# A change to a kernel

A Trainium2 kernel in raw Bass. Each change is traced through the code before it is run; then its result is given, and at the end why.

## The inputs

The reference program's inputs, by name, type and shape:

~~~text
x: float32 [16, 100, 512]
ctx_2048: float32 [16, 361, 512]
mask_BxS2_bk0: bool [16, 361]
g_xattn: float32 [1]
g_ffn: float32 [1]
L0_xattn_norm_w: float32 [512]
L0_xattn_wq: float32 [512, 512]
L0_xattn_wk: float32 [512, 512]
L0_xattn_wv: float32 [512, 512]
L0_xattn_wo: float32 [512, 512]
L0_xattn_wg: float32 [512, 512]
L0_ffn_gate_up_packed: int32 [2816, 64]
L0_ffn_gate_up_scales: float16 [4, 2816]
L0_ffn_down_packed: int32 [512, 176]
L0_ffn_down_scales: float16 [11, 512]
~~~

## The kernel

This version passes the check below. Parts that the changes do not touch are left out, as marked.

~~~python
from contextlib import ExitStack
import numpy as np
import concourse.bass as bass
from concourse import mybir
F32, F32R, BF16, F16 = mybir.dt.float32, mybir.dt.float32r, mybir.dt.bfloat16, mybir.dt.float16
I32, I16, U8 = mybir.dt.int32, mybir.dt.int16, mybir.dt.uint8
ALU = mybir.AluOpType
ACT = mybir.ActivationFunctionType
AXIS_X = mybir.AxisListType.X
B, L, D = 16, 100, 512
M = 361
HEADS, HD = 16, 32
KT = D // 128
NB = 4
GROUPS = B // NB
GT = NB * L
HG = 4
HPG = HEADS // HG
TAIL = 96
KC = NB * TAIL
CHUNK = 128
CHUNKS = KC // CHUNK
STEPS = HEADS
SEGMENTS = (((0, 96, 0), (96, 32, 1)), ((0, 64, 0), (64, 64, 1)), ((0, 32, 0), (32, 32, 1), (64, 64, 1)))
VW = HD + 2
HALF = D // 2
VALUES_SET = 2 + sum(len(rows) for rows in SEGMENTS)
FF = 1408
FT = FF // 128
TOKENS = B * L
TG = 320
# ... lines 32 to 35 left out
TILES_BESIDE = [[n for n, rows in enumerate(OTILES) if TG * (j - 1) < 128 * n + rows <= TG * j] for j in range(FGROUPS + 1)]
# ... lines 37 to 43 left out
def build(nc, x, ctx_tail, ctx_full, mask, mask_tail, g_xattn, g_ffn, norm_w, wq, wk, wv, wo, wg,
          packed, gu_scales, dn_scales, identity, shifts, x1_dram, gu_dram, dn_dram, out):
    es = ExitStack()
    with es:
        def sem(name):
            return es.enter_context(nc.semaphore(name))
        def sb(stack, name, shape, dt):
            return stack.enter_context(nc.sbuf_tensor(name, shape, dt))
        ident = sb(es, "ident", [128, 128], F32)
        shift = sb(es, "shift", [128, 1], I32)
        scale16 = sb(es, "scale16", [128, FT * 2 * KT], F16)
        scale32 = sb(es, "scale32", [128, FT, 2, KT], F32)
        normw = sb(es, "normw", [128, KT], F32)
        gates = sb(es, "gates", [128, 2], F32)
# ... lines 58 to 63 stand in the diff
        mv = sb(es, "mv", [128, 4, 2], F32)
        var = sb(es, "var", [128, 4], F32)
        rstd = sb(es, "rstd", [128, 4], F32)
        phase_a, phase_b, setup_a = ExitStack(), ExitStack(), ExitStack()
        W, raw = {}, {}
        def weight(name):
            hi = sb(phase_a, f"{name}_hi", [128, KT, D], F32R)
            with ExitStack() as arrival:
                raw[name] = sb(arrival, f"{name}_raw", [128, KT, D], F32)
            W[name] = [hi, sb(phase_a, f"{name}_lo", [128, KT, D], F32R)]
        weight("wv")
        ctx_raw = sb(phase_a, "ctx_raw", [128, KT, KC], F32)
        xn = sb(phase_a, "xn", [L, NB, D], F32)
        FIRST, OTHERS = slice(0, 128), slice(128, D)
        words = [sb(phase_a, f"words{s}", [128, D], I32) for s in range(2)]
        fp4 = sb(phase_a, "fp4", [128, D], I32)
        scale = sb(phase_a, "scale", [128, 2 * D], F16)
        scale_a = sb(phase_a, "scale_a", [128, 2 * D], F16)
        left = [sb(phase_a, f"left{s}", [128, 2 * D], F32R) for s in range(2)]
        weight("wq")
        weight("wk")
        ctxT = [sb(phase_a, f"ctxT_{half}", [128, KT, KC], F32R) for half in ("hi", "lo")]
        weight("wg")
# ... lines 87 to 93 stand in the diff
        nmax = sb(phase_a, "nmax", [L, 4, NB], F32)
        rinv = sb(phase_a, "rinv", [L, 4, NB], F32)
        probs = [sb(phase_a, f"probs{s}", [L, KC], F32) for s in range(2)]
        pT = [[sb(phase_a, f"pT{s}_{half}", [128, CHUNKS, L], F32R) for half in ("hi", "lo")] for s in range(2)]
        o = [sb(phase_a, f"o{s}", [L, NB, 128], F32) for s in range(2)]
        flags = sb(phase_a, "flags", [B, 2], F32)
        flagdiag = sb(phase_a, "flagdiag", [B, 2, B], BF16)
        weight("wo")
        xa = sb(phase_a, "xa", [L, 2, D], F32)
        maskall = sb(setup_a, "maskall", [B, M], U8)
# ... lines 104 to 109 stand in the diff
            for t in tiles:
                wgu[t] = sb(phase_b, f"wgu{t}", [128, KT, 256], F32R)
        def down_tiles(tiles):
            for c in tiles:
                wdn[c] = [sb(phase_b, f"wdn{c}_{half}", [128, D], F32R) for half in ("hi", "lo")]
        def hidden_tiles(tiles):
            for c in tiles:
                hT[c] = [sb(phase_b, f"hT{c}_{half}", [128, RING], F32R) for half in ("hi", "lo")]
        def turned_tiles(s):
            return [sb(phase_b, f"mT{s}_{half}", [128, KT, TG], F32R) for half in ("hi", "lo")]
# ... lines 120 to 147 left out
        bank = [es.enter_context(nc.psum_tensor(f"bank{i}", [128, 512], F32)) for i in range(8)]
        SC, PT, PV = bank[2:6], bank[6], bank[7]
# ... lines 150 to 155 left out
        s_w = {name: sem(f"{name}_loaded") for name in ("wq", "wk", "wv", "wg", "wo")}
# ... lines 157 to 165 left out
        s_pconst, s_vones = sem("pool_consts"), sem("value_blocks_set")
# ... lines 167 to 171 left out
        s_xa = [sem(f"residual_loaded{s}") for s in range(2)]
        s_pj, s_pjhi, s_pjlo = sem("projected"), sem("projection_hi"), sem("projection_lo")
        s_g, s_o = sem("gate_projected"), sem("out_projected")
# ... lines 175 to 180 stand in the diff
        f_pj, f_pjhi, f_pjlo = sem("full_projected"), sem("full_projection_hi"), sem("full_projection_lo")
        f_sc, f_max, f_exp = sem("full_scores_ready"), sem("full_max_ready"), sem("full_exp_done")
        f_pt, f_pthi, f_ptlo = sem("full_probsT_ready"), sem("full_probsT_hi"), sem("full_probsT_lo")
# ... lines 184 to 203 left out
        block = es.enter_context(nc.Block())
        HI, LO = 0, 1
# ... lines 206 to 209 left out
        FIRST_AT = {11: 0, 12: 1, 13: 2, 14: 3, 15: 4}
        AT_LAST = ("H", 5, "T3", 6, "O0", "O1", 7, "O2", "O3", 8, 9, 10)
        STATS_BESIDE, NORM_BESIDE, TURN_BESIDE = (0, 1, 2), (3, 4, 5), (5, 7, 9)
        STATS_BESIDE_0, NORM_BESIDE_0, TURN_BESIDE_0 = (2, 3, 4), (5, 6, 7), (7, 8, 9)
        def beside_tile(j, t, of_first, of_others):
            tiles = of_others if j else of_first
            return [m for m, at in enumerate(tiles) if at == t and j + 1 < FGROUPS]
# ... lines 217 to 241 left out
        PASSES = ((HI, HI), (HI, LO), (LO, HI))
# ... lines 243 to 294 left out
        def bank_of(c, name):
            return ({0: BANK_OF_FIRST, GROUPS - 1: BANK_OF_THIRD, GROUPS: BANK_OF_LAST}.get(c, BANK_OF) if isinstance(c, int) else BANK_OF)[name]
        def job_bank(c, name):
            return bank[bank_of(c, name)]
        def split_count(c, name):
            if isinstance(c, int) and c in (0, GROUPS):
# ... lines 301 to 305 left out
        def exists(c, name):
            return not isinstance(c, int) or (1 <= c if name in OF_LAST else 0 <= c < GROUPS)
        def before_in_bank(c, name, number):
            while True:
# ... lines 310 to 314 left out
                if isinstance(c, int) and c < 0:
# ... lines 316 to 319 left out
        def step_ahead(g, i):
            g, i = (g, i + AHEAD) if i + AHEAD < STEPS else (g + 1, i + AHEAD - STEPS)
            return [(g, i)] if not isinstance(g, int) or g < GROUPS else []
        def scores_at(g, i):
            if i % HPG != SCORES_AT:
                return []
            g, hg = (g, i // HPG + 1) if i // HPG + 1 < HG else (g + 1, 0)
            return [(g, hg)] if not isinstance(g, int) or g < GROUPS else []
        def last_step(g, i):
            return (g, i - 1) if i else (g - 1, STEPS - 1)
        def value_cols(name, vh, rows, blk):
            c, half = int(name[1]), "AB".index(name[0])
            cols = slice(HPG * 2 * VW * half, HPG * 2 * VW * (half + 1))
            return vb[vh][rows, c, blk, cols].rearrange("p (h w) -> p h w", w=VW)[:, :, 0:HD]
        def tails_do(engine):
            engine.wait_ge(s_setup, SETUP)
            return engine.value_load(tailsdo[0:1, 0:1], min_val=0, max_val=1)
        FULL_JOBS = [f"V{c}" for c in range(CHUNKS)] + ["X"] + [f"{k}{hg}" for hg in range(HG) for k in "KQT"]
# ... lines 338 to 343 stand in the diff
            sp.dma_start(gates[:, 0:1], g_xattn.unsqueeze(0).broadcast_to([128, 1])).then_inc(s_gates, 16)
            sp.dma_start(gates[:, 1:2], g_ffn.unsqueeze(0).broadcast_to([128, 1])).then_inc(s_gates, 16)
            sp.dma_start(maskall[:, :], mask).then_inc(s_mask, 16)
# ... lines 347 to 352 left out
            def load_tail_mask(g):
                sp.dma_start(mraw[:, :], mask_tail[bass.ds(g, 1), :].broadcast_to([128, KC])).then_inc(s_mraw, 16)
            def load_columns(name, w, cols, loaded):
                sp.dma_start(raw[name][:, :, cols], w.rearrange("(k p) n -> p k n", p=128)[:, :, cols]).then_inc(loaded, 16)
# ... lines 357 to 359 left out
            sp.dma_start(mraw[:, :], mask_tail[0:1, :].broadcast_to([128, KC])).then_inc(s_mraw, 16)
# ... lines 361 to 364 left out
            load_weight("wo", wo)
# ... lines 366 to 434 left out
            def full_loads(b):
                sp.dma_start(ctx_raw[:, :, 0:M], ctx_full[bass.ds(b, 1)].rearrange("o k p c -> p (o k) c")).then_inc(f_load, 16)
                sp.dma_start(xa[:, 0, :], x[bass.ds(b, 1)].rearrange("o t d -> (o t) d")).then_inc(f_load, 16)
                sp.dma_start(mraw[:, 0:M], mask[bass.ds(b, 1), :].broadcast_to([128, M])).then_inc(f_load, 16)
# ... lines 439 to 481 left out
            with sp.If(tails_do(sp)):
# ... lines 483 to 503 left out
                sp.wait_ge(s_sc, STEPS * GROUPS)
# ... lines 505 to 537 left out
                next_x1(2)
                sp.sem_inc(s_stored, 1)
                rest()
        @block.gpsimd
# ... lines 542 to 547 stand in the diff
                    wait_apart(pool, s_sc, STEPS * g)
                nc.gpsimd.tensor_scalar(mb[:, :], mraw[:, :], 1.0, MASKED, ALU.subtract, ALU.mult).then_inc(s_mb, 1)
            def ctx_lo(g, k):
                pool.wait_ge(s_ctxhi, KT * g + k + 1)
                nc.gpsimd.tensor_tensor(ctxT[LO][:, k, :], ctx_raw[:, k, :], ctxT[HI][:, k, :].bitcast(F32),
                                        ALU.subtract).then_inc(s_ctxlo, 1)
            def layer_pow(g, b):
# ... lines 555 to 561 stand in the diff
                    for b in NORM_AT.get(i, ()):
                        layer_pow(g + 1, b)
                    for k in CTX_AT.get(i, ()):
# ... lines 565 to 577 stand in the diff
                wait_apart(pool, s_vones, n + 2)
                nc.gpsimd.memset(vb[HI][first:first + count, c, blk, :].rearrange("p (h w) -> p h w", w=VW)[:, :, HD:HD + 1].bitcast(F32),
                                 1.0).then_inc(s_vones, 1)
            wait_apart(pool, s_vones, VALUES_SET)
            for k in range(KT):
                ctx_lo(0, k)
            mask_bias(0)
            for k in (0, 1):
                weight_lo("wv", k)
            for k in range(KT):
                pool.wait_ge(s_whole["wk"], k + 2)
                nc.gpsimd.tensor_tensor(W["wk"][LO][:, k, OTHERS], raw["wk"][:, k, OTHERS], W["wk"][HI][:, k, OTHERS].bitcast(F32), ALU.subtract)\
                  .then_inc(s_split["wk"], 1)
            for k in range(KT):
                weight_lo("wo", k)
            def ffn_rstd(j):
                pool.wait_ge(s_bln, 3 * j + 3)
                nc.gpsimd.tensor_tensor(rstd[:, 0:3], var[:, 0:3], halfpow[:, 0:3], ALU.pow).then_inc(s_bpow, 1)
            def hidden_lo(j, t):
                n = FT * j + t
                pool.wait_ge(s_hhi, n + 1)
                cols = ring(TG * j, TG)
                nc.gpsimd.tensor_tensor(hT[t][LO][:, cols], hidden[n % 2][:, :], hT[t][HI][:, cols].bitcast(F32), ALU.subtract)\
                  .then_inc(s_hlo, 1)
            def gate_sum(j, t):
# ... lines 603 to 605 left out
                nc.gpsimd.tensor_tensor(a[:, :], a[:, :], b[:, :], ALU.add).then_inc(s_gate_sum, 1)
            def up_sum(j, t):
# ... lines 608 to 610 left out
                nc.gpsimd.tensor_tensor(a[:, :], a[:, :], b[:, :], ALU.add).then_inc(s_up_sum, 1)
            def rms_tile(n):
                slot, rows = n % 2, OTILES[n]
                pool.wait_ge(s_ms, n + 1)
                nc.gpsimd.tensor_tensor(rrms[0:rows, slot:slot + 1], ms[0:rows, slot:slot + 1], halfpow[0:rows, 0:1], ALU.pow)\
                  .then_inc(s_rr, 1)
            def ffn_tile(j, t):
                for n in tiles_done(j, t):
                    rms_tile(n)
                gate_sum(j, t)
                for m in beside_tile(j, t, STATS_BESIDE_0, STATS_BESIDE):
                    if m == 2:
                        ffn_rstd(j + 1)
                if t:
                    hidden_lo(j, t - 1)
                elif j:
                    hidden_lo(j - 1, FT - 1)
                up_sum(j, t)
            def rest():
                for j in range(1, FGROUPS):
                    for t in range(FT):
                        ffn_tile(j, t)
                for n in tiles_done(FGROUPS, 0):
                    rms_tile(n)
                hidden_lo(FGROUPS - 1, FT - 1)
                for n in TILES_BESIDE[FGROUPS]:
                    rms_tile(n)
            with pool.If(tails_do(pool)):
                for i in range(LOOP_FROM):
                    step(0, i)
                with pool.Fori(0, GROUPS - 1) as g:
                    for i in range(LOOP_FROM, STEPS):
                        step(g, i)
                    for i in range(LOOP_FROM):
# ... lines 645 to 652 stand in the diff
                    pool.wait_ge(f_ln, 3 * b + 3)
                    nc.gpsimd.tensor_tensor(rstd[0:L, 0:1], var[0:L, 0:1], halfpow[0:L, 0:1], ALU.pow).then_inc(f_pow, 1)
                pool.wait_ge(f_pow, B)
                phase_barrier(pool)
                ffn_rstd(0)
                for t in range(FT):
                    ffn_tile(0, t)
                rest()
        @block.scalar
        def _(act):
            def weight_hi(name, k):
# ... lines 664 to 666 left out
                if name in ("wq", "wg"):
                    nc.scalar.activation(W[name][HI][:, k, :], src, ACT.Copy, scale=normw[:, k:k + 1]).then_inc(s_whole[name], 1)
                else:
                    nc.scalar.activation(W[name][HI][:, k, :], src, ACT.Copy).then_inc(s_whole[name], 1)
            def ctx_hi(g, k):
                if k == 0:
                    act.wait_ge(s_ctx, 16 * (g + 1))
                    if not isinstance(g, int) or g:
                        act.wait_ge(s_pj, split_count(g - 1, "K3"))
                nc.scalar.activation(ctxT[HI][:, k, :], ctx_raw[:, k, :], ACT.Copy).then_inc(s_ctxhi, 1)
            def job_hi(c, name):
                n = int(name[1])
                src = job_bank(c, name)
                if name[0] == "G":
                    act.wait_ge(s_g, NB * owner(c, name) + n + 1)
                    if not isinstance(owner(c, name), int) or owner(c, name):
# ... lines 683 to 686 left out
                if name[0] in "AB":
                    for first, count, blk in SEGMENTS[n]:
                        rows = slice(first, first + count)
                        last = nc.scalar.activation(value_cols(name, HI, rows, blk),
                                                    src[rows, 0:HALF].rearrange("p (h d) -> p h d", d=HD), ACT.Copy)
                elif name[0] == "X":
                    last = nc.scalar.activation(xT[HI][:, :, L * n:L * n + L],
                                                src[:, 0:KT * L].rearrange("p (k t) -> p k t", k=KT), ACT.Copy)
                elif name[0] == "Q":
                    last = nc.scalar.activation(qT[HI][:, :], src[:, 0:GT], ACT.Copy, scale=HD ** -0.5)
                elif name[0] == "K":
                    last = nc.scalar.activation(kT[HI][:, :], src[:, 0:KC], ACT.Copy)
                else:
                    last = nc.scalar.activation(oT[HI][:, n, :], src[:, 0:GT], ACT.Copy)
                last.then_inc(s_pjhi, 1)
            def exp_step(g, i):
                n = STEPS * g + i
                act.wait_ge(s_max, n + 1)
                if not isinstance(n, int) or n >= 2:
                    act.wait_ge(s_pt, n - 1)
                for b in range(NB):
                    cols = slice(TAIL * b, TAIL * b + TAIL)
                    last = nc.scalar.activation(probs[i % 2][:, cols], SC[i % HPG][0:L, cols], ACT.Exp, bias=nmax[:, i % 4, b:b + 1])
                last.then_inc(s_exp, 1)
            def probsT_hi(g, i):
                n = STEPS * g + i
                act.wait_ge(s_pt, n + 1)
                if not isinstance(n, int) or n >= 2:
# ... lines 715 to 722 stand in the diff
                    if job[1][0] != "O":
                        job_hi(*job)
                if last and i in TURNED_AT:
# ... lines 726 to 729 left out
                if last and i in FIRST_AT:
                    if i == min(FIRST_AT):
                        act.wait_ge(s_unit, 1)
                    ffn_tile(0, FIRST_AT[i])
# ... lines 734 to 740 left out
            for f in range(2):
                nc.scalar.activation(flagdiag[:, f, :], ident[0:B, 0:B], ACT.Copy, scale=flags[:, f:f + 1]).then_inc(s_setup, 1)
            act.wait_ge(s_normw, 16)
            def queries_hi(cols, loaded):
                act.wait_ge(loaded, 16)
                for k in range(KT):
                    nc.scalar.activation(W["wq"][HI][:, k, cols], raw["wq"][:, k, cols], ACT.Copy, scale=normw[:, k:k + 1])\
# ... lines 748 to 752 left out
            nc.scalar.activation(W["wk"][HI][:, :, FIRST], raw["wk"][:, :, FIRST], ACT.Copy).then_inc(s_whole["wk"], 1)
# ... lines 754 to 761 left out
            for k in range(KT):
                nc.scalar.activation(W["wk"][HI][:, k, OTHERS], raw["wk"][:, k, OTHERS], ACT.Copy).then_inc(s_whole["wk"], 1)
            def mT_hi(j, m):
                act.wait_ge(s_mt, 3 * j + m + 1)
                rows = ROWS[m]
                nc.scalar.activation(mT[j % 2][HI][:, :, 128 * m:128 * m + rows],
                                     turned(j, m)[:, 0:KT * rows].rearrange("p (k t) -> p k t", k=KT), ACT.Copy).then_inc(s_mthi, 1)
# ... lines 769 to 794 left out
            def hidden_hi(j, t):
# ... lines 796 to 799 left out
                nc.scalar.activation(hT[t][HI][:, ring(TG * j, TG)], hidden[n % 2][:, :], ACT.Copy).then_inc(s_hhi, 1)
# ... lines 801 to 807 left out
            def ffn_tile(j, t):
                for n in tiles_done(j, t):
                    square(n)
                for k in range(2):
                    scale_product(j, t, 0, k)
                scale_product(j, t, 1, 0)
                if t:
                    hidden_hi(j, t - 1)
                elif j:
                    hidden_hi(j - 1, FT - 1)
                scale_product(j, t, 1, 1)
                for m in beside_tile(j, t, TURN_BESIDE_0, TURN_BESIDE):
                    mT_hi(j + 1, m)
                tanh_gate(j, t)
            def rest():
                act.wait_ge(s_stored, 1)
                for j in range(1, FGROUPS):
                    for t in range(FT):
                        ffn_tile(j, t)
# ... lines 827 to 831 left out
            with act.If(tails_do(act)):
# ... lines 833 to 838 left out
                for i in range(LOOP_FROM):
                    step(0, i)
                    for name in ("wg", "wo") if i < KT else ():
                        weight_hi(name, i)
                with act.Fori(0, GROUPS - 1) as g:
                    for i in range(LOOP_FROM, STEPS):
                        step(g, i)
                    for i in range(LOOP_FROM):
                        step(g + 1, i)
# ... lines 848 to 854 stand in the diff
                rest()
            with act.Else():
                for name in ("wg", "wo"):
# ... lines 858 to 861 left out
                with act.Fori(0, B) as b:
                    act.wait_ge(f_load, 48 * b + 48)
                    for k in range(KT):
                        last = nc.scalar.activation(ctxT[HI][:, k, 0:M], ctx_raw[:, k, 0:M], ACT.Copy)
                    last.then_inc(f_ctxhi, 1)
                    for name in FULL_JOBS[0:CHUNKS + 1]:
                        full_hi(b, name)
                    for hg in range(HG):
                        full_hi(b, f"K{hg}")
                        full_hi(b, f"Q{hg}")
                        for h in range(HPG):
                            n = HEADS * b + HPG * hg + h
# ... lines 874 to 876 left out
                            nc.scalar.activation(pT[0][HI][:, :, :].rearrange("k c t -> k (c t)"), PT[:, 0:CHUNKS * L], ACT.Copy)\
                              .then_inc(f_pthi, 1)
                        full_hi(b, f"T{hg}")
# ... lines 880 to 886 left out
                for t in range(FT):
                    ffn_tile(0, t)
                rest()
        @block.vector
        def _(dve):
            dve.sem_inc(s_gated, NB)
            nc.vector.memset(mv[:, :, :], 0.0).then_inc(s_setup, 1)
            def weight_lo(name, k):
                dve.wait_ge(s_whole[name], k + 1)
                lo, hi = W[name][LO][:, k, :], W[name][HI][:, k, :].bitcast(F32)
                if name in ("wq", "wg"):
                    last = nc.vector.scalar_tensor_tensor(lo, raw[name][:, k, :], normw[:, k:k + 1], hi, ALU.mult, ALU.subtract)
                else:
                    last = nc.vector.tensor_tensor(lo, raw[name][:, k, :], hi, ALU.subtract)
                last.then_inc(s_split[name], 1)
            def job_lo(c, name):
# ... lines 903 to 905 left out
                if name[0] in "AB":
                    for first, count, blk in SEGMENTS[n]:
                        rows = slice(first, first + count)
                        last = nc.vector.tensor_tensor(value_cols(name, LO, rows, blk), src[rows, 0:HALF].rearrange("p (h d) -> p h d", d=HD),
                                                       value_cols(name, HI, rows, blk).bitcast(F32), ALU.subtract)
                elif name[0] == "X":
                    last = nc.vector.tensor_tensor(xT[LO][:, :, L * n:L * n + L], src[:, 0:KT * L].rearrange("p (k t) -> p k t", k=KT),
                                                   xT[HI][:, :, L * n:L * n + L].bitcast(F32), ALU.subtract)
                elif name[0] == "Q":
                    last = nc.vector.scalar_tensor_tensor(qT[LO][:, :], src[:, 0:GT], HD ** -0.5, qT[HI][:, :].bitcast(F32),
                                                          ALU.mult, ALU.subtract)
                elif name[0] == "K":
                    last = nc.vector.tensor_tensor(kT[LO][:, :], src[:, 0:KC], kT[HI][:, :].bitcast(F32), ALU.subtract)
                else:
                    last = nc.vector.tensor_tensor(oT[LO][:, n, :], src[:, 0:GT], oT[HI][:, n, :].bitcast(F32), ALU.subtract)
                last.then_inc(s_pjlo, 1)
            def layer_stats(g, b):
# ... lines 923 to 928 left out
                nc.vector.tensor_scalar(var[0:L, b:b + 1], mv[0:L, b, 1:2], 1.0 + RMS_EPS, LN_EPS * RMS_EPS, ALU.mult, ALU.add)\
                  .then_inc(s_ln, 1)
            def normalise(g, b):
                dve.wait_ge(s_pow, NB * g + b + 1)
                nc.vector.tensor_scalar(xn[:, b, :], xn[:, b, :], mv[0:L, b, 0:1], rstd[0:L, b:b + 1], ALU.subtract, ALU.mult)\
                  .then_inc(s_xn, 1)
            def row_max(g, i):
                dve.wait_ge(s_sc, STEPS * g + i + 1)
                nc.vector.tensor_reduce(nmax[:, i % 4, :], SC[i % HPG][0:L, 0:KC].rearrange("t (b k) -> t b k", b=NB),
                                        AXIS_X, ALU.max, negate=True).then_inc(s_max, 1)
            def probsT_lo(g, i):
                dve.wait_ge(s_pthi, STEPS * g + i + 1)
# ... lines 941 to 954 stand in the diff
                dve.wait_ge(s_o, n + 1)
                nc.vector.scalar_tensor_tensor(gate[b][:, :], gate[b][:, :], 1.0, job_bank(g + 1, f"O{b}")[0:L, :],
                                               ALU.add, ALU.mult).then_inc(s_gated, 1)
                dve.wait_ge(s_gated, NB + n + 1)
                dve.wait_ge(s_xa[b % 2], 32 * g + 16 * (b // 2 + 1))
                nc.vector.scalar_tensor_tensor(gate[b][:, :], gate[b][:, :], coef_a[0:L, bass.ds(n, 1)], xa[:, b % 2, :],
                                               ALU.mult, ALU.add).then_inc(s_x1, 1)
            def step(g, i, last=False, cycle=None):
                def dequant(place):
                    if cycle is not None:
                        for q, stage in DECODE_AT.get((i, place), ()):
                            decode(cycle, q, stage)
# ... lines 967 to 973 stand in the diff
                if not last:
                    for b in NORM_AT.get(i, ()):
                        layer_stats(g + 1, b)
# ... lines 977 to 994 left out
                if last and i in FIRST_AT:
                    ffn_tile(0, FIRST_AT[i])
# ... lines 997 to 1006 left out
            nc.vector.tensor_scalar(tailsdo[:, :], headmax[:, :], -1.0, 1.0, ALU.mult, ALU.add).then_inc(s_setup, 1)
            dve.wait_ge(s_tanh, 1)
            nc.vector.tensor_scalar(coef_a[0:L, :], FLAGS[0:L, 0:B], tanhs[0:L, 0:1], 0.5, ALU.mult, ALU.mult).then_inc(s_setup, 1)
            def queries_lo(cols, before):
                for k in range(KT):
                    dve.wait_ge(s_whole["wq"], before + k + 1)
                    nc.vector.scalar_tensor_tensor(W["wq"][LO][:, k, cols], raw["wq"][:, k, cols], normw[:, k:k + 1],
                                                   W["wq"][HI][:, k, cols].bitcast(F32), ALU.mult, ALU.subtract).then_inc(s_split["wq"], 1)
# ... lines 1015 to 1025 left out
            def decode(g, q, stage):
# ... lines 1027 to 1046 left out
                elif stage == 3:
# ... lines 1048 to 1050 left out
                    if down:
                        nc.vector.tensor_tensor(left[m % 2][:, :], code.bitcast(F16), scale_a[:, :], ALU.mult).then_inc(s_left, 1)
                    else:
                        nc.vector.tensor_copy(left[m % 2][:, :], code.bitcast(F16)).then_inc(s_left, 1)
                elif down:
# ... lines 1056 to 1058 left out
                    nc.vector.tensor_tensor(left[m % 2][:, :], code.bitcast(F16), scale[:, :], ALU.mult).then_inc(s_left, 1)
            def scales_cast():
                dve.wait_ge(s_shift, 16)
                dve.wait_ge(s_scales, 16)
                nc.vector.tensor_scalar(scale32[:, :, :, :].rearrange("p t i k -> p (t i k)"), scale16[:, :], FP4_UNIT, None,
                                        ALU.mult).then_inc(s_unit, 1)
            def ffn_stats(j, m):
# ... lines 1066 to 1077 left out
                nc.vector.tensor_scalar(var[:, 0:3], mv[:, 0:3, 1], LN_EPS, None, ALU.add).then_inc(s_bln, 1)
            def ffn_normalise(j, m):
# ... lines 1080 to 1082 left out
                for g in range(KT):
                    cols = slice(128 * g, 128 * g + 128)
# ... lines 1085 to 1094 left out
            def full_lo(b, name):
                dve.wait_ge(f_pjhi, full_count(b, name))
                n = int(name[1:] or 0)
                if name[0] == "V":
                    cols = [vb[half][:, n, 0, :].rearrange("p (h w) -> p h w", w=VW)[:, :, 0:HD] for half in (HI, LO)]
# ... lines 1100 to 1111 left out
            def scale_add(j, t, i, k):
# ... lines 1113 to 1116 left out
                nc.vector.scalar_tensor_tensor(onto, product_bank(j, t, i, k)[:, 0:TG], scale32[:, t, i, k:k + 1], onto,
                                               ALU.mult, ALU.add).then_inc(s_ed, 1)
# ... lines 1119 to 1125 left out
            def times_up(j, t):
# ... lines 1127 to 1129 left out
                nc.vector.tensor_tensor(hidden[n % 2][:, :], hidden[n % 2][:, :], part[n % 2][1][0][:, :], ALU.mult).then_inc(s_h, 1)
            def mean_square(n):
                slot, rows = n % 2, OTILES[n]
                dve.wait_ge(s_sq, n + 1)
                nc.vector.tensor_scalar(ms[0:rows, slot:slot + 1], ssq[0:rows, slot:slot + 1], 1.0 / D, RMS_EPS * (2 / FP4_UNIT) ** 2,
                                        ALU.mult, ALU.add).then_inc(s_ms, 1)
            def output_tile(n):
                slot, rows = n % 2, OTILES[n]
                dve.wait_ge(s_rr, n + 1)
                nc.vector.tensor_scalar(coef_y[0:rows, slot:slot + 1], rrms[0:rows, slot:slot + 1], tanhs[0:rows, 1:2], None,
                                        ALU.mult).then_inc(s_cy, 1)
                dve.wait_ge(s_cy, n + 1)
                dve.wait_ge(s_xr[slot], 16 * (n // 2 + 1))
                nc.vector.scalar_tensor_tensor(yo[slot][0:rows, :], bank[6 + slot][0:rows, :], coef_y[0:rows, slot:slot + 1],
                                               xr[slot][0:rows, :], ALU.mult, ALU.add).then_inc(s_yo, 1)
            def ffn_tile(j, t):
                for n in tiles_done(j, t):
                    mean_square(n)
                for k in (2, 3):
                    scale_add(j, t, 0, k)
                if t:
                    times_up(j, t - 1)
                elif j:
                    times_up(j - 1, FT - 1)
                for m in beside_tile(j, t, STATS_BESIDE_0, STATS_BESIDE):
                    ffn_stats(j + 1, m)
                for m in beside_tile(j, t, NORM_BESIDE_0, NORM_BESIDE):
                    ffn_normalise(j + 1, m)
                for k in (2, 3):
                    scale_add(j, t, 1, k)
                gated(j, t)
                for n in tiles_done(j, t):
                    output_tile(n)
                for m in beside_tile(j, t, TURN_BESIDE_0, TURN_BESIDE):
                    mT_lo(j + 1, m)
            def rest():
                for j in range(1, FGROUPS):
                    for t in range(FT):
                        ffn_tile(j, t)
# ... lines 1169 to 1176 left out
            with dve.If(tails_do(dve)):
# ... lines 1178 to 1180 left out
                for c in range(CHUNKS):
                    job_lo(0, f"A{c}")
                for i in range(LOOP_FROM):
                    step(0, i)
                    if i < KT:
                        weight_lo("wg", i)
                scales_cast()
                with dve.Fori(0, GROUPS - 1) as g:
                    for i in range(LOOP_FROM, STEPS):
                        step(g, i, cycle=g)
                    for i in range(LOOP_FROM):
                        step(g + 1, i, cycle=g)
                for i in range(LOOP_FROM, STEPS):
# ... lines 1194 to 1200 stand in the diff
                        ffn_tile(0, part_of)
                    else:
                        output(GROUPS - 1, int(part_of[1]))
                rest()
            with dve.Else():
                queries_lo(OTHERS, KT)
                for k in range(KT):
                    weight_lo("wg", k)
# ... lines 1209 to 1211 left out
                for half in range(2):
                    nc.vector.memset(ctxT[half][:, :, M:KC].bitcast(F32), 0.0).then_inc(f_ctx, 1)
                for c in range(CHUNKS):
                    nc.vector.memset(vb[HI][:, c, 0, :].rearrange("p (h w) -> p h w", w=VW)[:, :, HD:HD + 1].bitcast(F32), 1.0)\
                      .then_inc(f_ctx, 1)
                nc.vector.memset(mb[:, M:KC], -MASKED).then_inc(f_bias, 1)
                with dve.Fori(0, B) as b:
                    dve.wait_ge(f_load, 48 * b + 48)
                    nc.vector.tensor_scalar(mb[:, 0:M], mraw[:, 0:M], 1.0, MASKED, ALU.subtract, ALU.mult).then_inc(f_bias, 1)
# ... lines 1221 to 1224 left out
                    nc.vector.tensor_scalar(var[0:L, 0:1], mv[0:L, 0, 1:2], 1.0 + RMS_EPS, LN_EPS * RMS_EPS, ALU.mult, ALU.add)\
                      .then_inc(f_ln, 1)
                    dve.wait_ge(f_pow, b + 1)
                    nc.vector.tensor_scalar(xn[:, 0, :], xa[:, 0, :], mv[0:L, 0, 0:1], rstd[0:L, 0:1], ALU.subtract, ALU.mult)\
                      .then_inc(f_xn, 1)
                    dve.wait_ge(f_ctxhi, b + 1)
                    for k in range(KT):
                        last = nc.vector.tensor_tensor(ctxT[LO][:, k, 0:M], ctx_raw[:, k, 0:M], ctxT[HI][:, k, 0:M].bitcast(F32),
                                                       ALU.subtract)
                    last.then_inc(f_ctx, 1)
                    for name in FULL_JOBS[0:CHUNKS + 1]:
                        full_lo(b, name)
                    for hg in range(HG):
                        full_lo(b, f"K{hg}")
                        full_lo(b, f"Q{hg}")
                        for h in range(HPG):
                            n = HEADS * b + HPG * hg + h
# ... lines 1242 to 1244 left out
                            nc.vector.tensor_tensor(pT[0][LO][:, :, :].rearrange("k c t -> k (c t)"), PT[:, 0:CHUNKS * L],
# ... lines 1246 to 1248 left out
                            nc.vector.reciprocal(rinv[:, h, 0:1], PV[0:L, HD:HD + 1]).then_inc(f_inv, 1)
# ... lines 1250 to 1258 left out
                    nc.vector.scalar_tensor_tensor(xa[:, 0, :], gate[1][:, :], coef_a[0:L, bass.ds(b, 1)], xa[:, 0, :],
                                                   ALU.mult, ALU.add).then_inc(f_x1, 1)
# ... lines 1261 to 1277 left out
        def _(pe):
            def open_bank(c, name, number):
# ... lines 1280 to 1284 left out
                if other[0] == "S":
                    pe.wait_ge(s_exp, STEPS * owner(c, other) + HPG * n + number - 1)
# ... lines 1287 to 1292 left out
            def job(c, name):
# ... lines 1294 to 1296 left out
                if name[0] in "AB":
                    cols = slice(HALF * "AB".index(name[0]), HALF * "AB".index(name[0]) + HALF)
# ... lines 1299 to 1318 left out
                elif name[0] == "T":
                    pe.wait_ge(s_on, STEPS * owner(c, name) + HPG * n + HPG)
# ... lines 1321 to 1326 left out
                else:
                    pe.wait_ge(s_pjhi, split_count(c, "T3"))
                    for k in range(KT):
                        for half in (HI, LO):
                            nc.tensor.matmul(dst[0:L, :], oT[HI][:, k, L * n:L * n + L], W["wo"][half][:, k, :],
                                             start=k == 0 and half == HI, stop=False)
                    pe.wait_ge(s_pjlo, split_count(c, "T3"))
                    for k in range(KT):
                        last = nc.tensor.matmul(dst[0:L, :], oT[LO][:, k, L * n:L * n + L], W["wo"][HI][:, k, :],
# ... lines 1336 to 1339 left out
            def scores(g, hg):
                n = STEPS * g + HPG * hg
                behind = max(f"K{hg}", f"Q{hg}", key=order(g).index)
                if hg == 0:
                    pe.wait_ge(s_mb, g + 1)
                for h in range(HPG):
                    open_bank(g + 1 if f"S{hg}" in OF_LAST else g, f"S{hg}", 2 + h)
                    nc.tensor.matmul(SC[h][0:L, 0:KC], ones[HD * h:HD * h + 1, :], mb[HD * h:HD * h + 1, :], start=True, stop=False)
                pe.wait_ge(s_pjhi, split_count(g, behind))
                for p, (qh, kh) in enumerate(PASSES):
                    if p == 1:
                        pe.wait_ge(s_pjlo, split_count(g, behind))
                    for b in range(NB):
                        keys = slice(TAIL * b, TAIL * b + TAIL)
                        for h in range(HPG):
                            rows = slice(HD * h, HD * h + HD)
# ... lines 1356 to 1360 left out
            def transpose_probs(g, i):
                n = STEPS * g + i
                pe.wait_ge(s_exp, n + 1)
                if not isinstance(n, int) or n:
                    pe.wait_ge(s_ptlo, n)
                for c in range(CHUNKS):
                    last = nc.tensor.transpose(PT[:, L * c:L * c + L], probs[i % 2][:, CHUNK * c:CHUNK * c + CHUNK], ident[0:L, 0:L])
                last.then_inc(s_pt, 1)
            def attend(g, i):
                n = STEPS * g + i
                pe.wait_ge(s_ptlo, n + 1)
# ... lines 1372 to 1382 stand in the diff
                if not isinstance(g, int) or g or i:
                    attend(*last_step(g, i))
                for ahead in scores_at(g, i):
                    scores(*ahead)
                if isinstance(g, int) and (g, i) == (0, 5):
# ... lines 1388 to 1390 left out
                if isinstance(g, int) and (g, i) == (0, 0):
# ... lines 1392 to 1396 left out
                if last and i in FIRST_AT:
                    ffn_tile(0, FIRST_AT[i], True)
            pe.wait_ge(s_pconst, 2)
# ... lines 1400 to 1420 left out
            def open_bank_of(n, p, beside_attention):
# ... lines 1422 to 1431 left out
                elif beside_attention:
                    pe.wait_ge(s_exp, STEPS * GROUPS - HPG + PRODUCT_BANK[n, p] - 1)
            def full_job(b, name):
                n = int(name[1:] or 0)
                if name == FULL_JOBS[0]:
                    pe.wait_ge(f_ctx, b + 3 + CHUNKS)
# ... lines 1438 to 1452 left out
                else:
                    pe.wait_ge(f_on, HEADS * b + HPG * n + HPG)
# ... lines 1455 to 1467 left out
            def down(n, c):
                rows, slot = OTILES[n], n % 2
                cols = ring(128 * n, rows)
# ... lines 1471 to 1479 left out
            def ffn_tile(j, t, beside_attention=False):
                for m in beside_tile(j, t, TURN_BESIDE_0, TURN_BESIDE):
                    if (j, m) == (0, 2):
                        pe.wait_ge(s_gated, NB * (GROUPS + 1))
                    transpose_tile(j + 1, m)
                chunks = chunks_beside(j, t)
                products(j, t, 0, beside_attention)
                for n, c in chunks[:1]:
                    down(n, c)
                products(j, t, 1, beside_attention)
                for n, c in chunks[1:]:
                    down(n, c)
# ... lines 1492 to 1498 left out
            with pe.If(tails_do(pe)):
# ... lines 1500 to 1508 left out
                pe.wait_ge(s_split["wo"], KT)
# ... lines 1510 to 1524 left out
            with pe.Else():
# ... lines 1526 to 1528 left out
                with pe.Fori(0, B) as b:
# ... lines 1530 to 1532 left out
                    for hg in range(HG):
                        full_job(b, f"K{hg}")
                        full_job(b, f"Q{hg}")
                        pe.wait_ge(f_pjlo, full_count(b, f"Q{hg}"))
# ... lines 1537 to 1556 left out
                        full_job(b, f"T{hg}")
                    pe.wait_ge(f_pjlo, full_count(b, f"T{HG - 1}"))
                    product(FJ[0:L, :], lambda a, k: xT[a][:, k, 0:L], lambda a, k: W["wg"][a][:, k, :], KT).then_inc(f_g, 1)
                    product(FO[0:L, :], lambda a, k: oT[a][:, k, 0:L], lambda a, k: W["wo"][a][:, k, :], KT).then_inc(f_o, 1)
# ... lines 1561 to 1563 left out
                for t in range(FT):
                    ffn_tile(0, t)
                rest()
INPUTS = ("x", "ctx_tail", "ctx_full", "mask", "mask_tail", "g_xattn", "g_ffn", "norm_w", "wq", "wk", "wv", "wo", "wg",
# ... lines 1568 to 1573 left out
def lay_out(inputs):
# ... lines 1575 to 1581 left out
    def interleave(w):
        both = [hidden_order(w[:, i * FF:(i + 1) * FF], 1).reshape(w.shape[0], FT, 1, 128) for i in range(2)]
        return np.concatenate(both, 2).reshape(w.shape[0], 2 * FF)
# ... lines 1585 to 1593 left out
    return {
        "x": a["x"], "ctx_tail": tail, "ctx_full": ctx_t, "mask": keep, "mask_tail": keep[:, M - TAIL:].reshape(GROUPS, KC),
        "g_xattn": a["g_xattn"], "g_ffn": a["g_ffn"], "norm_w": a["L0_xattn_norm_w"].reshape(KT, 128).T,
        **{n: a[f"L0_xattn_{n}"].T for n in ("wq", "wk", "wv", "wo", "wg")},
        "packed": packed, "gu_scales": interleave(gs).reshape(KT, FT, 2, 128).transpose(3, 1, 2, 0).reshape(128, FT * 2 * KT),
        "dn_scales": dn_scales,
        "identity": np.eye(128, dtype=np.float32), "shifts": shifts.astype(np.int32),
    }
# ... lines 1602 to 1608 stand in the diff
        a = np.ascontiguousarray(laid[name])
        arrays[f"in_{name}"] = a
        args.append(nc.dram_tensor(f"in_{name}", a.shape, mybir.dt.from_np(a.dtype), kind="ExternalInput").ap())
    args.append(nc.dram_tensor("x1_scratch", (B, L, D), F32, kind="Internal").ap())
# ... lines 1613 to 1618 left out
~~~

## The check

Each version is built for the chip and then run in the instruction-level simulator with its race detector on. The run must end, and the outputs must be finite and agree with the reference within bounds. A version can fail by a data race, a semaphore race, a deadlock, NaN or inf, wrong values, a read of memory that it has not written, or a refusal by the build. The simulator fills memory that was never written with NaN and refuses most reads of bytes that still belong to an earlier tile. The race detector takes semaphore waits and drains, with what follows from them, as order. Queue order serves between TensorE's matmuls and transposes, except in the row-tile case below; on another engine it does not order a compute instruction's write after an earlier compute instruction's read, whatever the distance. It also counts as data races, when nothing orders them, two engines on one PSUM bank and 32-partition quadrant, reads included; two matmuls from different row tiles of one tiling mode into one bank and quadrant; and two Pool instructions in which different Q7 cores both read or both write the same 16 partitions, the cores being counted from each operand's start partition. A wait on an engine's compute instruction covers its earlier compute instructions. Most reads of SBUF or PSUM bytes last written under another tensor's name are refused, padding included.

## Change 1, to the kernel above

~~~diff
--- before.py
+++ after.py
@@ -58,6 +58,7 @@
         tanhs = sb(es, "tanhs", [128, 2], F32)
         halfpow = sb(es, "halfpow", [128, 4], F32)
         coef_a = sb(es, "coef_a", [128, B], F32)
+        inverse = sb(es, "inverse", [128, NB], F32)
         tailsdo = sb(es, "tailsdo", [1, 1], I32)
         headmax = sb(es, "headmax", [1, 1], F32)
         stats = sb(es, "stats", [128, 4, 6], F32)
@@ -87,7 +88,8 @@
         xT = [sb(phase_a, f"xT_{half}", [128, KT, GT], F32R) for half in ("hi", "lo")]
         kT = [sb(phase_a, f"kT_{half}", [128, KC], F32R) for half in ("hi", "lo")]
         qT = [sb(phase_a, f"qT_{half}", [128, GT], F32R) for half in ("hi", "lo")]
-        vb = [sb(phase_a, f"vb_{half}", [128, CHUNKS, 2, HEADS * VW], F32R) for half in ("hi", "lo")]
+        vb_both = sb(phase_a, "vb_both", [128, 2, CHUNKS, 2, HEADS * VW], F32R)
+        vb = [vb_both[:, half] for half in range(2)]
         mraw = sb(phase_a, "mraw", [128, KC], U8)
         mb = sb(phase_a, "mb", [128, KC], BF16)
         ones = sb(phase_a, "ones", [128, L], BF16)
@@ -104,6 +106,8 @@
         setup_a.close()
         oT = [sb(phase_a, f"oT_{half}", [128, HG, GT], F32R) for half in ("hi", "lo")]
         gate = [sb(phase_a, f"gate{b}", [L, D], F32) for b in range(NB)]
+        pv_low = sb(phase_a, "pv_low", [L, NB * VW], F32)
+        pv_sum = [sb(phase_a, f"pv_sum{s}", [L, NB * VW], F32) for s in range(2)]
         phase_a.close()
         wgu, wdn, hT = {}, {}, {}
         def gate_up_tiles(tiles):
@@ -175,6 +179,7 @@
         s_sc, s_max, s_exp = sem("scores_ready"), sem("max_ready"), sem("exp_done")
         s_pt, s_pthi, s_ptlo = sem("probsT_ready"), sem("probsT_hi"), sem("probsT_lo")
         s_pv, s_inv, s_on = sem("attn_ready"), sem("inverse_ready"), sem("attn_normed")
+        s_pvlow, s_pvsum = sem("attn_low_copied"), sem("attn_summed")
         s_gate, s_gated, s_x1 = sem("gate_ready"), sem("gated_ready"), sem("x1_ready")
         f_load, f_ctxhi, f_ctx, f_bias = sem("full_loaded"), sem("full_ctx_hi"), sem("full_ctx_split"), sem("full_bias")
         f_ln, f_pow, f_xn = sem("full_ln_chain"), sem("full_rstd"), sem("full_xn_ready")
@@ -338,6 +343,7 @@
         def full_count(b, name):
             return len(FULL_JOBS) * b + FULL_JOBS.index(name) + 1
         SETUP = 8
+        PV_LOW = 256
         FJ, FO = bank[0], bank[1]
         @block.sync
         def _(sp):
@@ -542,6 +548,7 @@
         def _(pool):
             nc.gpsimd.memset(halfpow[:, :], -0.5).then_inc(s_pconst, 1)
             nc.gpsimd.memset(ones[:, :], 1.0).then_inc(s_pconst, 1)
+            nc.gpsimd.memset(inverse[:, :], -1.0).then_inc(s_pconst, 1)
             def mask_bias(g):
                 wait_apart(pool, s_mraw, 16 * (g + 1))
                 if not isinstance(g, int) or g:
@@ -555,7 +562,18 @@
                 pool.wait_ge(s_ln, 3 * (NB * g + b) + 3)
                 nc.gpsimd.tensor_tensor(rstd[0:L, b:b + 1], var[0:L, b:b + 1], halfpow[0:L, b:b + 1], ALU.pow)\
                   .then_inc(s_pow, 1)
+            def attn_norm(g, i):
+                n, hg, h = STEPS * g + i, i // HPG, i % HPG
+                total = pv_sum[i % 2][:, :].rearrange("t (b w) -> t b w", w=VW)
+                pool.wait_ge(s_pvsum, n + 1)
+                nc.gpsimd.tensor_tensor(rinv[:, i % 4, :].unsqueeze(2), total[:, :, HD:HD + 1], inverse[0:L, :].unsqueeze(2), ALU.pow)\
+                  .then_inc(s_inv, 1)
+                pool.wait_ge(s_inv, n + 1)
+                nc.gpsimd.tensor_tensor(o[hg % 2][:, :, HD * h:HD * h + HD], total[:, :, 0:HD],
+                                        rinv[:, i % 4, :].unsqueeze(2).broadcast_to([L, NB, HD]), ALU.mult).then_inc(s_on, 1)
             def step(g, i, last=False):
+                if not isinstance(g, int) or g or i:
+                    attn_norm(*last_step(g, i))
                 if last and i == STATS_AT:
                     ffn_rstd(0)
                 if not last:
@@ -565,13 +583,15 @@
                         ctx_lo(g + 1, k)
                     if i == MASK_AT:
                         mask_bias(g + 1)
+                if last and i in FIRST_AT:
+                    ffn_tile(0, FIRST_AT[i])
             def weight_lo(name, k):
                 pool.wait_ge(s_whole[name], k + 1)
                 nc.gpsimd.tensor_tensor(W[name][LO][:, k, :], raw[name][:, k, :], W[name][HI][:, k, :].bitcast(F32), ALU.subtract)\
                   .then_inc(s_split[name], 1)
             nc.gpsimd.memset(vb[HI][:, :, :, :].bitcast(F32), 0.0).then_inc(s_vones, 1)
             nc.gpsimd.memset(vb[LO][:, :, :, :].bitcast(F32), 0.0).then_inc(s_vones, 1)
-            pool.wait_ge(s_pconst, 2)
+            pool.wait_ge(s_pconst, 3)
             for b in range(NB):
                 layer_pow(0, b)
             for n, (c, first, count, blk) in enumerate((c, *seg) for c in range(CHUNKS) for seg in SEGMENTS[c]):
@@ -645,8 +665,11 @@
                         step(g + 1, i)
                 for i in range(LOOP_FROM, STEPS):
                     step(GROUPS - 1, i, True)
-                for t in range(FT):
-                    ffn_tile(0, t)
+                for part_of in AT_LAST:
+                    if part_of == "H":
+                        attn_norm(GROUPS - 1, STEPS - 1)
+                    elif isinstance(part_of, int):
+                        ffn_tile(0, part_of)
                 rest()
             with pool.Else():
                 with pool.Fori(0, B) as b:
@@ -715,8 +738,16 @@
                     act.wait_ge(s_pv, n - 1)
                 nc.scalar.activation(pT[i % 2][HI][:, :, :].rearrange("k c t -> k (c t)"), PT[:, 0:CHUNKS * L],
                                      ACT.Copy).then_inc(s_pthi, 1)
+            def attn_low(g, i):
+                n = STEPS * g + i
+                act.wait_ge(s_pv, n + 1)
+                if not isinstance(n, int) or n:
+                    act.wait_ge(s_pvsum, n)
+                nc.scalar.activation(pv_low[:, :], PV[0:L, PV_LOW:PV_LOW + NB * VW], ACT.Copy).then_inc(s_pvlow, 1)
             def step(g, i, last=False):
                 probsT_hi(g, i)
+                if not isinstance(g, int) or g or i:
+                    attn_low(*last_step(g, i))
                 for ahead in step_ahead(g, i):
                     exp_step(*ahead)
                 for job in beside(g, i):
@@ -848,7 +879,9 @@
                 for i in range(LOOP_FROM, STEPS):
                     step(GROUPS - 1, i, True)
                 for part_of in AT_LAST:
-                    if part_of == "T3":
+                    if part_of == "H":
+                        attn_low(GROUPS - 1, STEPS - 1)
+                    elif part_of == "T3":
                         job_hi(GROUPS, "T3")
                     elif isinstance(part_of, int):
                         ffn_tile(0, part_of)
@@ -941,14 +974,12 @@
                 nc.vector.tensor_tensor(pT[i % 2][LO][:, :, :].rearrange("k c t -> k (c t)"), PT[:, 0:CHUNKS * L],
                                         pT[i % 2][HI][:, :, :].rearrange("k c t -> k (c t)").bitcast(F32), ALU.subtract)\
                   .then_inc(s_ptlo, 1)
-            def attn_norm(g, i):
-                n, hg, h = STEPS * g + i, i // HPG, i % HPG
-                pv = PV[0:L, 0:NB * VW].rearrange("t (b w) -> t b w", w=VW)
-                dve.wait_ge(s_pv, n + 1)
-                nc.vector.reciprocal(rinv[:, i % 4, :].unsqueeze(2), pv[:, :, HD:HD + 1]).then_inc(s_inv, 1)
-                dve.wait_ge(s_inv, n + 1)
-                nc.vector.tensor_tensor(o[hg % 2][:, :, HD * h:HD * h + HD], pv[:, :, 0:HD],
-                                        rinv[:, i % 4, :].unsqueeze(2).broadcast_to([L, NB, HD]), ALU.mult).then_inc(s_on, 1)
+            def attn_sum(g, i):
+                n = STEPS * g + i
+                dve.wait_ge(s_pvlow, n + 1)
+                if not isinstance(n, int) or n >= 2:
+                    dve.wait_ge(s_on, n - 1)
+                nc.vector.tensor_tensor(pv_sum[i % 2][:, :], PV[0:L, 0:NB * VW], pv_low[:, :], ALU.add).then_inc(s_pvsum, 1)
             def output(g, b):
                 n = NB * g + b
                 dve.wait_ge(s_gate, n + 1)
@@ -967,7 +998,7 @@
                 probsT_lo(g, i)
                 dequant(0)
                 if not isinstance(g, int) or g or i:
-                    attn_norm(*last_step(g, i))
+                    attn_sum(*last_step(g, i))
                 for ahead in step_ahead(g, i):
                     row_max(*ahead)
                 dequant(1)
@@ -1194,7 +1225,7 @@
                     step(GROUPS - 1, i, True)
                 for part_of in AT_LAST:
                     if part_of == "H":
-                        attn_norm(GROUPS - 1, STEPS - 1)
+                        attn_sum(GROUPS - 1, STEPS - 1)
                     elif part_of == "T3":
                         job_lo(GROUPS, "T3")
                     elif isinstance(part_of, int):
@@ -1372,11 +1403,14 @@
                 if i in (0, STEPS // 2):
                     pe.wait_ge(s_pjlo, split_count(g, "B2" if i else "A2"))
                 if not isinstance(n, int) or n:
-                    pe.wait_ge(s_on, n)
+                    pe.wait_ge(s_pvsum, n)
+                both = PV[0:L, :].rearrange("t (a w) -> t a w", a=2)
                 for c in (0, 2, 1):
-                    for p, (ph, vh) in enumerate(PASSES):
-                        last = nc.tensor.matmul(PV[0:L, VW * c:VW * c + 2 * VW].rearrange("t (b w) -> t b w", w=VW), pT[i % 2][ph][:, c, :],
-                                                vb[vh][:, c, :, VW * i:VW * i + VW], start=c == 0 and p == 0, stop=c == 1 and p == 2)
+                    cols = slice(VW * c, VW * c + 2 * VW)
+                    nc.tensor.matmul(both[:, :, cols].rearrange("t a (b w) -> t a b w", w=VW), pT[i % 2][HI][:, c, :],
+                                     vb_both[:, :, c, :, VW * i:VW * i + VW], start=c == 0, stop=False)
+                    last = nc.tensor.matmul(both[:, 0, cols].rearrange("t (b w) -> t b w", w=VW), pT[i % 2][LO][:, c, :],
+                                            vb[HI][:, c, :, VW * i:VW * i + VW], start=False, stop=c == 1)
                 last.then_inc(s_pv, 1)
             def step(g, i, last=False):
                 transpose_probs(g, i)
@@ -1602,7 +1636,7 @@
 def kernel(**inputs):
     import concourse.bacc as bacc
     from concourse.bass_utils import run_bass_kernel_spmd
-    nc = bacc.Bacc("TRN2", target_bir_lowering=False, num_devices=1)
+    nc = bacc.Bacc("TRN2", target_bir_lowering=False, num_devices=1, dynamic_dma_scratch_size=8192)
     arrays, args = {}, []
     laid = lay_out(inputs)
     for name in INPUTS:
~~~

### Trace

1. The diff, hunk by hunk.
   - `inverse` [128, NB] F32 is new in `es`, 16 bytes per partition.
   - `vb` becomes two views of `vb_both` [128, 2, CHUNKS, 2, HEADS * VW], with the same bytes in all.
   - `pv_low` (4*34*4 = 544 bytes) and two `pv_sum` (1088 bytes) are new in `phase_a`.
   - Semaphores `s_pvlow` and `s_pvsum` are new, and so is `PV_LOW = 256`.
   - Pool: a memset of `inverse` raises `s_pconst` to 3. `attn_norm` moves to Pool, at the head of `step`. `ffn_tile` calls move into `step` and the `AT_LAST` loop.
   - ACT: `attn_low` follows `probsT_hi` in `step`, and runs at "H".
   - DVE: `attn_norm` is replaced by `attn_sum`, which adds the two PV halves.
   - PE: `attend` uses two matmuls per chunk, into columns 0.. and 256.. of bank 7, and waits on `s_pvsum`.
   - `dynamic_dma_scratch_size=8192` in the Bacc call.

2. Space. Growth is 544 + 1088 + 16 = 1648 bytes per partition. The Trainium skill's SBUF page gives a 16 KiB DMA scratch carveout. The new argument names 8192, which points to freed room. The full total cannot be formed from the printed lines.

3. `inverse` and `s_pconst`. PE keeps `pe.wait_ge(s_pconst, 2)`, meant for `ones`. Pool memsets `halfpow`, `ones`, `inverse` in that order, so the second increment is still the one for `ones`. Pool itself takes `pool.wait_ge(s_pconst, 3)` before any use of `inverse`. Both waits cover what they need.

4. `attend` shapes. For c = 0, 2, 1 the columns are 0–67, 68–135, 34–101, repeated at +256. The last column is 256 + 135 = 391, inside the 512 fp32 of one bank. Each moving operand has 2*2*34 = 136 columns for HI and 68 for LO. Only the first matmul at c == 0 has `start`. By the PSUM page it clears the bits of the whole bank, so c == 2 overwrites its fresh columns and c == 1 adds in both halves. The products are HI*HI and LO*HI in the first half and HI*LO in the second: the same three passes. `stop=False` on the HI matmul at c == 1 is harmless on the chip, since `last_mm` acts as 0x0.

5. Bank 7 between engines. PE raises `s_pv` to n+1. ACT waits for that and reads the second half. DVE waits `s_pvlow, n + 1` and reads the first half. PE waits `s_pvsum, n` before the next attend. So ACT, DVE and PE take turns on the bank. GpSimd reads only `pv_sum`, which is SBUF, so its lack of a PSUM port is respected.

6. Buffer reuse. `pv_low` is rewritten after `act.wait_ge(s_pvsum, n)`, which covers the sum of step n-1. `pv_sum[i % 2]` is rewritten after `s_on` reaches n-1, which is the norm of step n-2. `rinv[:, i % 4]` at n was last read at n-4, and the chain s_on → DVE → s_pvsum covers that. `o[hg % 2]` had its PE reads ordered through `s_pv`; the chain s_pv → s_pvlow → s_pvsum carries that on to Pool. No open pair is seen here.

7. Now the waits as a cycle. `attn_sum` has `if not isinstance(n, int) or n >= 2: dve.wait_ge(s_on, n - 1)`. The only printed increments of `s_on` now come from Pool's `attn_norm`. Is Pool free to reach that early enough? Before `with pool.If(tails_do(pool))`, the Pool stream holds `for k in range(KT): weight_lo("wo", k)`, each with `pool.wait_ge(s_whole[name], k + 1)`. Its last trip needs `s_whole["wo"]` at 4.

8. Who raises `s_whole["wo"]`? On the tails path it is ACT: `step(0, i)` and then `for name in ("wg", "wo") if i < KT else (): weight_hi(name, i)`. The trips give 1 after step(0,0), 2 after step(0,1), 3 after step(0,2) and 4 only after step(0,3) on ACT. So Pool cannot leave its setup, and cannot run `attn_norm(0, 0)` in its `step(0, 1)`, until ACT has finished step(0,3) and issued the fourth piece.

9. First trips on DVE, with `s_on` at 0.
   - step(0,0): no sum.
   - step(0,1): `attn_sum(0, 0)`, n = 0, waits `s_pvlow` 1 only.
   - step(0,2): `attn_sum(0, 1)`, n = 1, waits `s_pvlow` 2 only.
   - step(0,3): `attn_sum(0, 2)`, n = 2, waits `s_pvlow` 3 and then `s_on` 1.
   That last wait stops DVE. In DVE's step the `row_max(*ahead)` calls come after `attn_sum`, so step(0,3)'s row_max(0, 3+AHEAD) is behind it.

10. ACT at step(0,3). `probsT_hi(0, 3)`, then `attn_low(0, 2)`: it waits `s_pv` 3 and `s_pvsum` 2, which the first two sums supply. Next comes `for ahead in step_ahead(g, i): exp_step(*ahead)`, that is exp_step(0, 3+AHEAD), with `act.wait_ge(s_max, n + 1)`, n = 3 + AHEAD. The value of AHEAD is on a left-out line, but both engines use the same `step_ahead`, so it cancels: this exp needs the row_max that DVE issues in its own step(0,3), the one held in step 9. For g = 0 `step_ahead` always returns one entry.

11. Could something break the ring? `s_on` would need an initial increment. The old `attend` used `pe.wait_ge(s_on, n)` to mean n finished norms, so a head start would have let PE overwrite PV too early. Could an extra row_max come earlier? The left-out lines 1178 to 1180 hold the prologue, but one more there would shift every count of `s_max`. Could `weight_hi("wo", 3)` be issued earlier? Its printed place is inside the loop, after the step. The ring is: Pool waits `s_whole["wo"]` 4 ← ACT, held at exp waiting `s_max` ← DVE, held at `s_on` 1 ← Pool.

12. Did the old code have this ring? DVE normalised by itself, needing only `s_pv`, and Pool's first steps carried only preparation for the next group, so Pool could stand in `weight_lo("wo", 3)` through the first steps without holding DVE. The dependence is new.

13. Later places, briefly. Pool's `AT_LAST` loop skips "T3" and the "O" parts and takes `ffn_tile(0, 5..10)`. With `FIRST_AT` supplying 0..4, all 11 tiles occur once. Data order there looks sound.

14. Weighing. The added accesses appear ordered and the arithmetic holds. The wait ring of steps 7 to 11 does not depend on timing: in group 0, step 3, Pool, ACT and DVE should each wait on the next, before any output is written. A build refusal over space cannot be excluded, but nothing printed points to one. The forecast is a deadlock.

Verdict before the run: it deadlocks (chance of passing: 4 in 100).

### Result

The version deadlocked.

~~~text
DeadlockException: Deadlock detected!
simulate(): machine quiescent with 48 timeline(s) still parked — deadlock:
  core 0 I-14804: parked on SemWait { wait: SyncWait { sync_type: semaphore, id: 199, ant_name: Some("piece_decoded"), wait_mode: sem_ge_reg, wait_value: None, wait_reg: Some("SP_tmp_116") }, receive_overhead_ns: 0 }
  core 0 I-2057: parked on SemWait { wait: SyncWait { sync_type: semaphore, id: 152, ant_name: Some("max_ready"), wait_mode: sem_ge_imm, wait_value: Some(6), wait_reg: None }, receive_overhead_ns: 4 }
  core 0 I-4870: parked on SemWait { wait: SyncWait { sync_type: semaphore, id: 159, ant_name: Some("attn_normed"), wait_mode: sem_ge_imm, wait_value: Some(1), wait_reg: None }, receive_overhead_ns: 7 }
  core 0 I-8802: parked on SemWait { wait: SyncWait { sync_type: semaphore, id: 161, ant_name: Some("attn_summed"), wait_mode: sem_ge_imm, wait_value: Some(3), wait_reg: None }, receive_overhead_ns: 29 }
[cut]
~~~

## Trying a fix

Steps 7 to 11 found it. `max_ready` 6 is ACT's exp_step(0, 5), `attn_normed` 1 is DVE's attn_sum(0, 2), and `attn_summed` 3 is PE's attend(0, 3). Pool's own line, the wait for `s_whole["wo"]` 4, is likely among those cut.

~~~diff
--- before.py
+++ after.py
@@ -609,6 +609,4 @@
                 nc.gpsimd.tensor_tensor(W["wk"][LO][:, k, OTHERS], raw["wk"][:, k, OTHERS], W["wk"][HI][:, k, OTHERS].bitcast(F32), ALU.subtract)\
                   .then_inc(s_split["wk"], 1)
-            for k in range(KT):
-                weight_lo("wo", k)
             def ffn_rstd(j):
                 pool.wait_ge(s_bln, 3 * j + 3)
@@ -659,4 +657,6 @@
                 for i in range(LOOP_FROM):
                     step(0, i)
+                    if i < KT:
+                        weight_lo("wo", i)
                 with pool.Fori(0, GROUPS - 1) as g:
                     for i in range(LOOP_FROM, STEPS):
@@ -673,4 +673,6 @@
                 rest()
             with pool.Else():
+                for k in range(KT):
+                    weight_lo("wo", k)
                 with pool.Fori(0, B) as b:
                     pool.wait_ge(f_ln, 3 * b + 3)
~~~

Piece i of `wo` now follows Pool's step(0, i), as on ACT. DVE's step(0, 3) needs one norm, behind only piece 0, which ACT issues after step(0, 0); later steps keep that distance. Both branches still give `s_split["wo"]` four increments. PE's wait for four likely stands after its first steps. The risks left are the unprinted MASK_AT, whose wait could now hold the norms, and phase_b tiles placed over `pv_low` or `pv_sum`. A pass is more likely than not. Chance of passing: 77 in 100.

The patched version passed the check.

The run confirms that with each `wo` piece behind its own step the waits resolve; it was not run on a chip. It does not test the `Else` hunk apart. The patch cures the fault and keeps the change. It gives up splitting `wo` ahead of Pool's branch, and each piece i now stands ahead of `attn_norm(0, i)`. DVE could likely take the pieces beside `wg` instead, untested. The try guessed at left-out lines for PE's wait and `MASK_AT`; nothing there stopped this run.

## Why change 1 failed

The deciding rule comes from the code: each engine's stream meets its waits in order, and no other printed increment of `s_on` exists. Before the change DVE raised `s_on` itself, so Pool's stand in its setup held no norm. A chip would hang too: the Trainium skill's page on debugging hangs names an unsatisfiable set of semaphore waits as a cause.

The trace in hindsight. The forecast was right. Steps 7 to 10 hold and decided it. The exp that ACT was held at has n = 5 in step 3, so AHEAD is 2, which step 10 left open. Step 11 rested on left-out lines where it placed the prologue; the result settles that nothing there breaks the ring. The space doubt of step 2 is settled for this build, since the program was built and simulated. The patched version keeps the new buffers, the two-half PV and the shared bank, so the orders closed in steps 3 to 6 held in the simulator.

To carry over. When work moves to another engine, list the waits in that engine's stream ahead of each new increment, and follow each to its producer to see whether that producer depends on that increment.
